# A change to a kernel

A Trainium2 kernel in Tile for eight cores. Each change is traced through the code before it is run; then its result is given, and at the end why.

## The inputs

From the reference program:

~~~python
kernel_name = 'mk_audio_tower_d1_tok_audfeat2048_r4_d5baf7'
~~~

The reference program's inputs, by name, type and shape, before any split over the cores:

~~~text
x: bfloat16 [8, 750, 320]
L0_tok_ln_pre_g: bfloat16 [640]
L0_tok_ln_pre_b: bfloat16 [640]
L0_tok_router_w: bfloat16 [8, 640]
L0_tok_router_b: bfloat16 [8]
L0_tok_shared_w12: bfloat16 [256, 640]
L0_tok_shared_w3: bfloat16 [512, 128]
L0_tok_experts_w12: bfloat16 [8, 256, 640]
L0_tok_experts_w3: bfloat16 [8, 512, 128]
L0_tok_ln_post_g: bfloat16 [512]
L0_tok_ln_post_b: bfloat16 [512]
L0_attn_Wq: bfloat16 [2048, 512]
L0_attn_bq: bfloat16 [2048]
L0_attn_Wk: bfloat16 [512, 512]
L0_attn_bk: bfloat16 [512]
L0_attn_Wv: bfloat16 [512, 512]
L0_attn_bv: bfloat16 [512]
L0_attn_Wo: bfloat16 [512, 2048]
L0_ffn_gate_w: bfloat16 [8, 512]
L0_ffn_w_gate: bfloat16 [8, 512, 352]
L0_ffn_w_up: bfloat16 [8, 512, 352]
L0_ffn_w_down: bfloat16 [8, 352, 512]
L0_ffn_shgate_w: bfloat16 [512]
L0_ffn_shw_gate: bfloat16 [512, 704]
L0_ffn_shw_up: bfloat16 [512, 704]
L0_ffn_shw_down: bfloat16 [704, 512]
~~~

## The kernel

This version passes the check below. Lines that stand in the diff are not repeated here, as marked.

~~~python
# ... lines 1 to 4 stand in the diff
F32 = mybir.dt.float32
F16 = mybir.dt.float16
ACT = mybir.ActivationFunctionType
ALU = mybir.AluOpType
AX = mybir.AxisListType
T = 375
NT = [128, 128, 119]
E = 8
HF = 352
HS = 704
CAP = 128
NS = E * CAP
LIM = 128
def input_shard_spec():
    return {"x": (("core_a", "core_b", "hbm"), None, None)}
def kernel(tc, ins, outs):
    nc = tc.nc
    out = outs[0]
    x = ins["x"]
    with tc.sbuf_pool(name="w", bufs=1) as wp, tc.sbuf_pool(name="c", bufs=1) as cp, \
            tc.sbuf_pool(name="s", bufs=2) as sp, tc.psum_pool(name="ps", bufs=1) as psp, \
            tc.tile_pool(name="dram", bufs=1, space=bass.MemoryType.DRAM) as dp:
        def bank(tag, bufs, shape, dt):
            t = psp.tile([128, 512 if dt == F32 else 1024], dt, name=tag, tag=tag, bufs=bufs)
            f = 1
            for v in shape[1:]:
                f *= v
            t = t[0:shape[0], 0:f]
            return t.rearrange("p (a b) -> p a b", a=shape[1]) if len(shape) == 3 else t
        def mm(shape, dt=F32):
            return bank("mm", 4, shape, dt)
        def acct(shape, dt=F32):
            return bank("acc", 3, shape, dt)
        def sm(shape, dt=F32):
            return bank("sm", 1, shape, dt)
        aw = tc.alloc_tile_pool(name="aw", bufs=1)
        tp = tc.alloc_tile_pool(name="tok", bufs=1)
# ... lines 42 to 73 stand in the diff
        wvT = aw.tile([128, 4, 512], BF, name="wvT")
        wqT = aw.tile([128, 4, 2048], BF, name="wqT")
        woT = aw.tile([128, 16, 512], BF, name="woT")
        wgf = wp.tile([128, 4 * E * HF + 32], BF, name="wg")
        wuf = wp.tile([128, 4 * E * HF + 32], BF, name="wu")
        nc.vector.memset(wgf[:, 4 * E * HF:], 0.0)
        nc.vector.memset(wuf[:, 4 * E * HF:], 0.0)
        wg = wgf[:, 0:4 * E * HF].rearrange("p (k e h) -> p k e h", k=4, e=E)
        wu = wuf[:, 0:4 * E * HF].rearrange("p (k e h) -> p k e h", k=4, e=E)
        swg = wp.tile([128, 4, HS], BF, name="swg")
# ... lines 84 to 94 stand in the diff
        nc.sync.dma_start_transpose(out=wvT[:], in_=ins["L0_attn_Wv"][:, :])
        nc.sync.dma_start_transpose(out=wqT[:], in_=ins["L0_attn_Wq"][:, :])
        nc.sync.dma_start_transpose(out=woT[:], in_=ins["L0_attn_Wo"][:, :])
        nc.sync.dma_start(out=swg[:], in_=ins["L0_ffn_shw_gate"].rearrange("(k p) h -> p k h", p=128))
        nc.sync.dma_start(out=swu[:], in_=ins["L0_ffn_shw_up"].rearrange("(k p) h -> p k h", p=128))
        nc.sync.dma_start(out=swd[:, 0:5, :], in_=ins["L0_ffn_shw_down"][0:640, :].rearrange("(k p) h -> p k h", p=128))
        nc.sync.dma_start(out=swd[0:64, 5, :], in_=ins["L0_ffn_shw_down"][640:704, :])
        for k in range(4):
            nc.sync.dma_start(out=wg[:, k, :, :], in_=ins["L0_ffn_w_gate"][:, k * 128:(k + 1) * 128, :].rearrange("e p h -> p e h"))
            nc.sync.dma_start(out=wu[:, k, :, :], in_=ins["L0_ffn_w_up"][:, k * 128:(k + 1) * 128, :].rearrange("e p h -> p e h"))
        def stats(src_chunks, n, eps):
            st = sp.tile([128, len(src_chunks), 6], F32, name="st", bufs=3)
            for c, a in enumerate(src_chunks):
                nc.vector.bn_stats(out=st[:n, c, :], in_=a)
# ... lines 109 to 159 stand in the diff
        nc.scalar.copy(rwT[:], p[:])
        rgb = cp.tile([128, 2, 5, 8], F32, name="rgb")
        rg = cp.tile([128, 5, 32], BF, name="rg")
        for v in range(2):
            nc.gpsimd.tensor_tensor(out=rgb[:, v], in0=rwT[:], in1=colv[:, v * 5:v * 5 + 5].unsqueeze(2).to_broadcast([128, 5, 8]), op=ALU.mult)
            nc.gpsimd.tensor_copy(rg[:, :, v * 16:v * 16 + 8], rgb[:, v])
            nc.gpsimd.tensor_tensor(out=rg[:, :, v * 16 + 8:v * 16 + 16], in0=rgb[:, v], in1=rg[:, :, v * 16:v * 16 + 8], op=ALU.subtract)
        xT = tp.tile([128, 5, 384], BF, name="xT", tag="xa")
        for k in range(5):
            p = mm([128, 384], BF)
            for i in range(3):
                nc.tensor.transpose(p[:, i * 128:(i + 1) * 128], xt[:, i, k * 128:(k + 1) * 128], idb[:])
            nc.scalar.copy(xT[:, k, :], p[:])
        pr = sm([128, 4, 32])
# ... lines 174 to 183 stand in the diff
                nc.tensor.transpose(p[:, i * 128:(i + 1) * 128], n16[:, i, k * 128:(k + 1) * 128], idh[:])
            if k % 2 == 0:
                nc.scalar.activation(out=nxT[:, k, :], in_=p[:], func=ACT.Identity, scale=colv[:, k:k + 1], bias=colv[:, 5 + k:6 + k])
# ... lines 187 to 208 stand in the diff
        nc.scalar.activation(out=ex[:], in_=ex[:], func=ACT.Exp)
        nc.vector.tensor_tensor(out=mk[:], in0=lg[:], in1=mx[:, :, 1:2].to_broadcast([128, 3, 8]), op=ALU.is_ge)
        nc.vector.tensor_reduce(out=z[:], in_=ex[:], axis=AX.X, op=ALU.add)
        nc.vector.tensor_mul(ex[:], ex[:], mk[:])
# ... lines 213 to 219 stand in the diff
            g = mm([128, T])
            u = mm([128, T])
            for k in range(5):
# ... lines 223 to 238 stand in the diff
        lT = cp.tile([128, 4, 384], F16, name="lT")
        sk = cp.tile([128, 3, 512], BF, name="sk")
        nc.gpsimd.memset(sk[96:128, 2, :], 0.0)
        va = cp.tile([128, 3, 4, 130], BF, name="va")
        nc.gpsimd.memset(va[:, :, :, 128:130], 1.0)
        h = cp.tile([128, 3, 512], F32, name="h", tag="hn")
        def w3_stage(i):
            n = NT[i]
            acc = acct([128, 512])
            for q, e in enumerate(order):
                nc.tensor.matmul(acc[:n, :], lhsT=actT[:, e, i * 128:i * 128 + n], rhs=w3T[:, 0, e * 512:(e + 1) * 512],
                                 start=q == 0, stop=q == 8)
            mv, rs = stats([acc[:n, :]], n, 1e-6)
            nc.vector.scalar_tensor_tensor(out=h[:n, i, :], in0=acc[:n, :], scalar=mv[:n, 0:1], in1=pg[:n, :],
                                           op0=ALU.subtract, op1=ALU.mult)
# ... lines 254 to 260 stand in the diff
            for k in range(4):
# ... lines 262 to 279 stand in the diff
            kv_stage(i)
        tp.release()
        wdp = tc.alloc_tile_pool(name="wdp", bufs=1)
        tp2 = tc.alloc_tile_pool(name="att", bufs=1)
        wd = wdp.tile([128, E, 3, 512], BF, name="wd")
        for j in range(2):
            nc.sync.dma_start(out=wd[:, :, j, :], in_=ins["L0_ffn_w_down"][:, j * 128:(j + 1) * 128, :].rearrange("e p h -> p e h"))
        nc.sync.dma_start(out=wd[0:96, :, 2, :], in_=ins["L0_ffn_w_down"][:, 256:352, :].rearrange("e p h -> p e h"))
        attT = tp2.tile([128, 16, 384], BF, name="attT")
        sqT = tp2.tile([128, 8, T], BF, name="sqT")
        kv = cp.tile([128, 4, 130], BF, name="kv")
        def kv_group(g):
            pkv = acct([128, 130])
            for i in range(3):
                n = NT[i]
                nc.tensor.matmul(pkv[:], lhsT=sk[:n, i, g * 128:(g + 1) * 128], rhs=va[:n, i, g, :], start=i == 0, stop=i == 2)
            nc.vector.tensor_copy(kv[:, g, :], pkv[:])
        def q_head(hh):
            pq = mm([128, T])
            for k in range(4):
                nc.tensor.matmul(pq[:], lhsT=wqT[:, k, hh * 128:(hh + 1) * 128], rhs=lT[:, k, 0:T], start=k == 0, stop=k == 3)
            eq = sp.tile([128, T], BF, name="eq")
            nc.scalar.activation(out=eq[:], in_=pq[:], func=ACT.Relu, scale=-1.0, bias=nbq[:, hh:hh + 1])
            nc.scalar.activation(out=eq[:], in_=eq[:], func=ACT.Exp, scale=-1.0)
            nc.vector.scalar_tensor_tensor(out=sqT[:, hh % 8, :], in0=pq[:], scalar=bq1[:, hh:hh + 1], in1=eq[:], op0=ALU.add, op1=ALU.max)
        def att_group(g, i):
            n = NT[i]
            pn = sm([128, 4])
            for j in range(4):
                hh = g * 4 + j
                nc.tensor.matmul(pn[:n, j:j + 1], lhsT=sqT[:, hh % 8, i * 128:i * 128 + n], rhs=kv[:, g, 128:129], start=True, stop=True)
            rn = sp.tile([128, 4], F32, name="rn", bufs=3)
            nc.vector.tensor_scalar_add(rn[:n], pn[:n], 1e-6)
            nc.vector.reciprocal(rn[:n], rn[:n])
            po = acct([128, 4, 128])
            for j in range(4):
                hh = g * 4 + j
                nc.tensor.matmul(po[:n, j, :], lhsT=sqT[:, hh % 8, i * 128:i * 128 + n], rhs=kv[:, g, 0:128], start=True, stop=True)
            if n < 128:
                at = tp2.tile([128, 512], BF, name="at2", bufs=2)
                nc.gpsimd.memset(at[96:128, :], 0.0)
            else:
                at = tp2.tile([128, 512], BF, name="at", bufs=3)
            nc.vector.tensor_mul(at[:n, :].rearrange("p (j e) -> p j e", j=4), po[:n],
                                 rn[:n].unsqueeze(2).to_broadcast([n, 4, 128]))
            nc.sync.dma_start_transpose(out=attT[:, g * 4:(g + 1) * 4, i * 128:(i + 1) * 128], in_=at[:])
        for g in range(4):
            q_head(g * 4)
            q_head(g * 4 + 1)
            if g == 0:
                for gg in range(4):
                    kv_group(gg)
            else:
                att_group(g - 1, 0)
            q_head(g * 4 + 2)
            if g > 0:
                att_group(g - 1, 1)
# ... lines 337 to 372 stand in the diff
            nc.vector.tensor_sub(l2lo[:n, :], l2n[:n, :], l2[:n, i, :])
            return l2lo
        def l2_stage(i, l2lo):
            n = NT[i]
            p = mm([128, 4, 128], F16)
            for k in range(4):
                nc.tensor.transpose(p[:, k, :], l2[:, i, k * 128:(k + 1) * 128], idh[:])
            nc.scalar.copy(l2T[:, :, i * 128:(i + 1) * 128], p[:])
            p = mm([128, 4, 128], F16)
            for k in range(4):
                nc.tensor.transpose(p[:, k, :], l2lo[:, k * 128:(k + 1) * 128], idh[:])
            loT = sp.tile([128, 4, 128], F16, name="loT", bufs=2)
            nc.vector.tensor_copy(loT[:], p[:])
            pl = sm([128, 9])
            for k in range(4):
# ... lines 388 to 431 stand in the diff
            g = mm([128, t1 - t0])
            u = mm([128, t1 - t0])
            for k in range(4):
                nc.tensor.matmul(g[:m], lhsT=swg[:, k, sl], rhs=l2T[:, k, t0:t1], start=k == 0, stop=k == 3)
            for k in range(4):
                nc.tensor.matmul(u[:m], lhsT=swu[:, k, sl], rhs=l2T[:, k, t0:t1], start=k == 0, stop=k == 3)
            s = sp.tile([128, 384], BF, name="s", bufs=3)
            nc.scalar.activation(out=s[:m, 0:t1 - t0], in_=g[:m], func=ACT.Silu)
            nc.vector.tensor_mul(shT[:m, j, t0:t1], s[:m, 0:t1 - t0], u[:m])
        for j in range(6):
            shared_gu(j, 0, 256)
            if j == 2:
                l2_stage(2, lo2)
        for j in range(6):
            shared_gu(j, 256, T)
        pt = sm([128, 8])
        for j in range(3):
            nc.tensor.matmul(pt[:], lhsT=ones[:NT[j], :], rhs=msk[:NT[j], j, :], start=j == 0, stop=j == 2)
        cnt = cp.tile([128, 1], F32, name="cnt")
        cnti = cp.tile([128, 1], mybir.dt.int32, name="cnti")
        nc.vector.tensor_reduce(out=cnt[:], in_=pt[:], axis=AX.X, op=ALU.max)
        nc.vector.tensor_copy(cnti[:], cnt[:])
        def shared_down(i):
            n = NT[i]
            acc = acct([128, 512])
            for j in range(6):
# ... lines 458 to 465 stand in the diff
            for (dst, wf) in ((g, wgf), (u, wuf)):
                for j in range(3):
                    for k in range(4):
                        c = (k * E + e) * HF + j * 128
                        nc.tensor.matmul(dst[:, j * 128:(j + 1) * 128], lhsT=wf[:, c:c + 128], rhs=xgT[:, k, e * CAP:(e + 1) * CAP],
                                         start=k == 0, stop=k == 3)
            s = sp.tile([128, 384], BF, name="s", bufs=3)
            nc.scalar.activation(out=s[:], in_=g[:], func=ACT.Silu)
            a = sp.tile([128, 384], BF, name="a", bufs=3)
            nc.vector.tensor_mul(a[:], s[:], u[:])
            return a
        def expert_down(e, a):
            y = acct([128, 512])
            for j in range(3):
                m = min(128, HF - j * 128)
                nc.tensor.matmul(y[:], lhsT=a[:m, j * 128:(j + 1) * 128], rhs=wd[:m, e, j, :], start=j == 0, stop=j == 2)
            ys = sp.tile([128, 512], BF, name="ys", bufs=3)
            if e % 2 == 0:
                nc.scalar.copy(ys[:], y[:])
            else:
                nc.vector.tensor_copy(ys[:], y[:])
            nc.sync.dma_start(out=yd[e * CAP:(e + 1) * CAP, :], in_=ys[:])
        prev = None
        for e in range(E):
            a = expert_gu(e)
            if prev is not None:
                expert_down(e - 1, prev)
            prev = a
        shared_down(0)
        expert_down(E - 1, prev)
        shared_down(1)
        shared_down(2)
        for i in range(3):
            n = NT[i]
# ... lines 500 to 506 stand in the diff
            fw = sp.tile([128, 2], F32, name="fw")
            fo = sp.tile([128, 2, 8], F32, name="fo")
# ... lines 509 to 522 stand in the diff
                    m = min(128, HF - j * 128)
                    sl = slice(j * 128, j * 128 + m)
                    g = mm([128, T])
                    u = mm([128, T])
                    for k in range(4):
                        nc.tensor.matmul(g[:m], lhsT=wg[:, k, e, sl], rhs=l2T[:, k, 0:T], start=k == 0, stop=k == 3)
                    for k in range(4):
# ... lines 530 to 536 stand in the diff
                    nc.scalar.activation(out=s[:m, 0:T], in_=g[:m], func=ACT.Silu)
                    a = sp.tile([128, 384], BF, name="a", bufs=3)
                    nc.vector.tensor_mul(a[:m, 0:T], s[:m, 0:T], u[:m])
                    nc.vector.tensor_mul(a[:m, 0:T], a[:m, 0:T], cbs[:m])
                    for i in range(3):
                        n = NT[i]
                        nc.tensor.matmul(acc[i][:n, :], lhsT=a[:m, i * 128:i * 128 + n], rhs=wd[:m, e, j, :],
                                         start=e == 0 and j == 0, stop=e == E - 1 and j == 2)
            for i in range(3):
                n = NT[i]
                nc.vector.tensor_add(h2[:n, i, :], acc[i][:n, :], h2[:n, i, :])
# ... lines 548 to 565 stand in the diff
~~~

## The check

Each version is built for the chip and then run in the instruction-level simulator with its race detector on. The run must end, and the outputs must be finite and agree with the reference within bounds. A version can fail by a data race, a semaphore race, a deadlock, NaN or inf, wrong values, a read of memory that it has not written, or a refusal by the build. The simulator fills memory that was never written with NaN and refuses most reads of bytes that still belong to an earlier tile. Tile gives a tile its slot at its first write; tiles of one tag take their slots in the order in which the code first writes them, while other ready work may be reordered; a deadlock over slots is found when the kernel is built.

## Change 1, to the kernel above

~~~diff
--- before.py
+++ after.py
@@ -1,4 +1,4 @@
-from concourse import mybir
+from concourse import libnrt, mybir
 import concourse.bass as bass
 from concourse.masks import make_identity
 BF = mybir.dt.bfloat16
@@ -42,32 +42,28 @@
         idb = cp.tile([128, 128], BF, name="idb")
         make_identity(nc, idb[:])
         idh = cp.tile([128, 128], F16, name="idh")
-        nc.gpsimd.tensor_copy(idh[:], idb[:])
+        nc.vector.tensor_copy(idh[:], idb[:])
         mhalf = cp.tile([128, 1], F32, name="mhalf")
-        nc.gpsimd.memset(mhalf[:], -0.5)
+        nc.vector.memset(mhalf[:], -0.5)
         ones = cp.tile([128, 128], BF, name="ones")
         nc.vector.memset(ones[:], 1.0)
         xt = tp.tile([128, 3, 640], BF, name="xt")
-        nc.vector.memset(xt[96:128, 2, :], 0.0)
         xr = x[0].rearrange("(t two) d -> t (two d)", two=2)
         nc.sync.dma_start(out=xt[:, 0, :], in_=xr[0:128, :])
-        nc.scalar.dma_start(out=xt[:, 1, :], in_=xr[128:256, :])
+        nc.sync.dma_start(out=xt[:, 1, :], in_=xr[128:256, :])
         nc.sync.dma_start(out=xt[0:119, 2, :], in_=xr[256:375, :])
-        rows = cp.tile([26, 128], BF, name="rows")
+        nc.sync.dma_start(out=xt[119:128, 2, :], in_=xr[0:9, :])
+        rows = cp.tile([10, 128], BF, name="rows")
+        rowb = cp.tile([16, 128], BF, name="rowb")
+        rw = cp.tile([8, 640], BF, name="rw")
+        rb_bc = cp.tile([128, 8], BF, name="rb_bc")
+        gw = cp.tile([9, 512], BF, name="gw")
+        pg = cp.tile([128, 512], BF, name="pg")
+        pb = cp.tile([128, 512], BF, name="pb")
+        bkv = cp.tile([1, 1024], BF, name="bkv")
         nc.scalar.dma_start(out=rows[0:5, :], in_=ins["L0_tok_ln_pre_g"].rearrange("(k p) -> k p", p=128))
         nc.scalar.dma_start(out=rows[5:10, :], in_=ins["L0_tok_ln_pre_b"].rearrange("(k p) -> k p", p=128))
-        nc.scalar.dma_start(out=rows[10:26, :], in_=ins["L0_attn_bq"].rearrange("(k p) -> k p", p=128))
-        rw = cp.tile([8, 640], BF, name="rw")
         nc.scalar.dma_start(out=rw[:], in_=ins["L0_tok_router_w"][:, :])
-        rb_bc = cp.tile([128, 8], BF, name="rb_bc")
-        nc.scalar.dma_start(out=rb_bc[:], in_=ins["L0_tok_router_b"][:].partition_broadcast(128))
-        gw = cp.tile([9, 512], BF, name="gw")
-        nc.scalar.dma_start(out=gw[0:8, :], in_=ins["L0_ffn_gate_w"][:, :])
-        nc.scalar.dma_start(out=gw[8:9, :], in_=ins["L0_ffn_shgate_w"][:].unsqueeze(0))
-        pg = cp.tile([128, 512], BF, name="pg")
-        pb = cp.tile([128, 512], BF, name="pb")
-        bk = cp.tile([128, 512], BF, name="bk")
-        bv = cp.tile([128, 512], BF, name="bv")
         w12T = tp.tile([128, 5, 9 * 256], BF, name="w12T")
         w3T = tp.tile([128, 1, 9 * 512], BF, name="w3T")
         wkT = aw.tile([128, 4, 512], BF, name="wkT")
@@ -84,11 +80,17 @@
         swu = wp.tile([128, 4, HS], BF, name="swu")
         swd = wp.tile([128, 6, 512], BF, name="swd")
         nc.sync.dma_start_transpose(out=w12T[:, :, 2048:2304], in_=ins["L0_tok_shared_w12"][:, :])
+        nc.sync.dma_start(out=rb_bc[:], in_=ins["L0_tok_router_b"][:].partition_broadcast(128))
         w12f = ins["L0_tok_experts_w12"].rearrange("e r d -> (e r) d")
         for e in range(0, E, 2):
             nc.sync.dma_start_transpose(out=w12T[:, :, e * 256:(e + 2) * 256], in_=w12f[e * 256:(e + 2) * 256, :])
-        for t_, n_ in ((pg, "L0_tok_ln_post_g"), (pb, "L0_tok_ln_post_b"), (bk, "L0_attn_bk"), (bv, "L0_attn_bv")):
+        for t_, n_ in ((pg, "L0_tok_ln_post_g"), (pb, "L0_tok_ln_post_b")):
             nc.sync.dma_start(out=t_[:], in_=ins[n_][:].partition_broadcast(128))
+        nc.sync.dma_start(out=bkv[:, 0:512], in_=ins["L0_attn_bk"][:].unsqueeze(0))
+        nc.sync.dma_start(out=bkv[:, 512:1024], in_=ins["L0_attn_bv"][:].unsqueeze(0))
+        nc.sync.dma_start(out=rowb[:], in_=ins["L0_attn_bq"].rearrange("(k p) -> k p", p=128))
+        nc.sync.dma_start(out=gw[0:8, :], in_=ins["L0_ffn_gate_w"][:, :])
+        nc.sync.dma_start(out=gw[8:9, :], in_=ins["L0_ffn_shgate_w"][:].unsqueeze(0))
         nc.sync.dma_start_transpose(out=w3T[:, :, 4096:4608], in_=ins["L0_tok_shared_w3"][:, :])
         nc.sync.dma_start_transpose(out=w3T[:, :, 0:4096], in_=ins["L0_tok_experts_w3"].rearrange("e o h -> (e o) h"))
         nc.sync.dma_start_transpose(out=wkT[:], in_=ins["L0_attn_Wk"][:, :])
@@ -109,51 +111,48 @@
             mv = sp.tile([128, 2], F32, name="mv", bufs=3)
             nc.vector.bn_aggr(out=mv[:n, :], in_=st[:n])
             rs = sp.tile([128, 1], F32, name="rs", bufs=3)
-            nc.gpsimd.tensor_scalar_add(rs[:n], mv[:n, 1:2], eps)
+            nc.vector.tensor_scalar_add(rs[:n], mv[:n, 1:2], eps)
             nc.gpsimd.tensor_tensor(out=rs[:n], in0=rs[:n], in1=mhalf[:n], op=ALU.pow)
             return mv, rs
         def normalize(dst, src, mv, rs, n):
             nc.vector.tensor_scalar(out=dst, in0=src, scalar1=mv[:n, 0:1], scalar2=rs[:n, 0:1],
                                     op0=ALU.subtract, op1=ALU.mult)
-        colv = cp.tile([128, 26], F32, name="colv")
+        def normalize_act(dst, src, mv, rs, n):
+            nm = sp.tile([128, 1], F32, name="nm", bufs=3)
+            nc.vector.scalar_tensor_tensor(out=nm[:n], in0=mv[:n, 0:1], scalar=-1.0, in1=rs[:n], op0=ALU.mult, op1=ALU.mult)
+            nc.scalar.activation(out=dst, in_=src, func=ACT.Identity, scale=rs[:n, 0:1], bias=nm[:n, 0:1])
+        colv = cp.tile([128, 10], F32, name="colv")
         bq1 = cp.tile([128, 16], F32, name="bq1")
         nbq = cp.tile([128, 16], F32, name="nbq")
         rwT = cp.tile([128, 5, 8], BF, name="rwT")
         gwT = cp.tile([128, 4, 9], BF, name="gwT")
         nxT = tp.tile([128, 5, 384], F16, name="nxT")
         n16 = cp.tile([128, 3, 640], F16, name="n16", tag="hn")
-        combT = cp.tile([9, 2, 384], F16, name="combT")
+        combT = cp.tile([16, 384], F16, name="combT")
         ln = cp.tile([128, 3, 512], F16, name="ln")
-        sel = cp.tile([9, 9, 128], BF, name="sel")
-        nmean = cp.tile([128, 3], F32, name="nmean")
-        rstd = cp.tile([128, 3], F32, name="rstd")
+        sel = cp.tile([16, 8, 128], BF, name="sel")
         c1 = cp.tile([128, 8], F32, name="c1")
         c0 = cp.tile([128, 8], F32, name="c0")
         prs = cp.tile([128, 4, 32], F32, name="prs")
+        mvs, rss = [], []
         for i in range(3):
             mv, rs = stats([xt[:, i, 0:320], xt[:, i, 320:640]], 128, 1e-6)
             normalize(n16[:, i, :], xt[:, i, :], mv, rs, 128)
-            nc.gpsimd.tensor_scalar_mul(nmean[:, i:i + 1], mv[:, 0:1], -1.0)
-            nc.gpsimd.tensor_copy(rstd[:, i:i + 1], rs[:])
-        nc.gpsimd.memset(sel[:], 1.0)
-        nc.gpsimd.affine_select(out=sel[:], in_=sel[:], compare_op=ALU.is_equal, fill=0.0, base=0,
-                                pattern=[[-1, 9], [0, 128]], channel_multiplier=1)
-        nc.gpsimd.memset(ln[96:128, 2, :], 0.0)
+            mvs.append(mv)
+            rss.append(rs)
         tri = cp.tile([128, 128], BF, name="tri")
         nc.gpsimd.affine_select(out=tri[:], in_=ones[:], compare_op=ALU.is_gt, fill=0.0, base=0,
                                 pattern=[[1, 128]], channel_multiplier=-1)
         iota8 = cp.tile([128, 8], F32, name="iota8")
         nc.gpsimd.iota(iota8[:], pattern=[[1, 8]], base=0, channel_multiplier=0, allow_small_or_imprecise_dtypes=True)
         zt = sp.tile([128, 512], F16, name="zt", tag="l2lo", bufs=3)
-        nc.gpsimd.memset(zt[:], 0.0)
+        nc.vector.memset(zt[:], 0.0)
         xg = dp.tile([NS, 512], F16, name="xg")
         yd = dp.tile([NS, 512], BF, name="yd")
-        nc.gpsimd.dma_start(out=xg[:].rearrange("(s p) d -> p s d", p=128), in_=zt[:].unsqueeze(1).to_broadcast([128, 8, 512]))
-        p = mm([128, 26], BF)
-        nc.tensor.transpose(p[:], rows[:], idb[0:26, 0:26])
+        nc.sync.dma_start(out=xg[:].rearrange("(s p) d -> p s d", p=128), in_=zt[:].unsqueeze(1).to_broadcast([128, 8, 512]))
+        p = mm([128, 10], BF)
+        nc.tensor.transpose(p[:], rows[:], idb[0:10, 0:10])
         nc.scalar.copy(colv[:], p[:])
-        nc.gpsimd.tensor_scalar_add(bq1[:], colv[:, 10:26], 1.0)
-        nc.gpsimd.tensor_scalar_mul(nbq[:], colv[:, 10:26], -1.0)
         p = mm([128, 5, 8], BF)
         for k in range(5):
             nc.tensor.transpose(p[:, k, :], rw[:, k * 128:(k + 1) * 128], idb[0:8, 0:8])
@@ -174,10 +173,6 @@
         for i in range(4):
             for k in range(5):
                 nc.tensor.matmul(pr[:, i, :], lhsT=xT[:, k, i * 128:(i + 1) * 128] if i < 3 else ones[:], rhs=rg[:, k, :], start=k == 0, stop=k == 4)
-        p = mm([128, 4, 10], BF)
-        for k in range(4):
-            nc.tensor.transpose(p[:, k, 0:9], gw[:, k * 128:(k + 1) * 128], idb[0:9, 0:9])
-        nc.scalar.copy(gwT[:], p[:, :, 0:9])
         for k in range(5):
             p = acct([128, 384], F16)
             for i in range(3):
@@ -187,22 +182,21 @@
             else:
                 nc.vector.tensor_scalar(out=nxT[:, k, :], in0=p[:], scalar1=colv[:, k:k + 1], scalar2=colv[:, 5 + k:6 + k],
                                         op0=ALU.mult, op1=ALU.add)
-        lgm = cp.tile([128, 3, 8], F32, name="lgm")
         lg = cp.tile([128, 3, 8], F32, name="lg")
         mx = cp.tile([128, 3, 8], F32, name="mx")
         ex = cp.tile([128, 3, 8], F32, name="ex")
         mk = cp.tile([128, 3, 8], F32, name="mk")
         z = cp.tile([128, 3], F32, name="z")
         d = cp.tile([128, 3], F32, name="d")
-        comb = cp.tile([128, 3, 8], F16, name="comb")
+        comb = cp.tile([128, 3, 16], F16, name="comb")
         nc.vector.tensor_copy(prs[:], pr[:])
         nc.vector.tensor_add(lg[:], prs[:, 0:3, 0:8], prs[:, 0:3, 8:16])
-        nc.vector.tensor_add(c1[:], prs[:, 3, 0:8], prs[:, 3, 8:16])
+        nc.vector.scalar_tensor_tensor(out=c1[:], in0=prs[:, 3, 0:8], scalar=-1.0, in1=prs[:, 3, 8:16], op0=ALU.mult, op1=ALU.subtract)
         nc.vector.tensor_add(c0[:], prs[:, 3, 16:24], prs[:, 3, 24:32])
         nc.vector.tensor_add(c0[:], c0[:], rb_bc[:])
         for i in range(3):
-            nc.vector.scalar_tensor_tensor(out=lg[:, i, :], in0=c1[:], scalar=nmean[:, i:i + 1], in1=lg[:, i, :], op0=ALU.mult, op1=ALU.add)
-            nc.vector.scalar_tensor_tensor(out=lg[:, i, :], in0=lg[:, i, :], scalar=rstd[:, i:i + 1], in1=c0[:], op0=ALU.mult, op1=ALU.add)
+            nc.vector.scalar_tensor_tensor(out=lg[:, i, :], in0=c1[:], scalar=mvs[i][:, 0:1], in1=lg[:, i, :], op0=ALU.mult, op1=ALU.add)
+            nc.vector.scalar_tensor_tensor(out=lg[:, i, :], in0=lg[:, i, :], scalar=rss[i][:, 0:1], in1=c0[:], op0=ALU.mult, op1=ALU.add)
         for i in range(3):
             nc.vector.max(out=mx[:, i, :], in_=lg[:, i, :])
         nc.vector.tensor_sub(ex[:], lg[:], mx[:, :, 0:1].to_broadcast([128, 3, 8]))
@@ -213,7 +207,11 @@
         nc.vector.tensor_reduce(out=d[:], in_=ex[:], axis=AX.X, op=ALU.add)
         nc.vector.scalar_tensor_tensor(out=d[:], in0=z[:], scalar=1e-20, in1=d[:], op0=ALU.mult, op1=ALU.add)
         nc.vector.reciprocal(d[:], d[:])
-        nc.vector.tensor_mul(comb[:], ex[:], d[:].unsqueeze(2).to_broadcast([128, 3, 8]))
+        nc.vector.tensor_mul(ex[:], ex[:], d[:].unsqueeze(2).to_broadcast([128, 3, 8]))
+        nc.vector.tensor_copy(comb[:, :, 0:8], ex[:])
+        nc.vector.tensor_sub(comb[:, :, 8:16], ex[:], comb[:, :, 0:8])
+        nc.scalar.copy(sel[:], idb[0:16, 0:8].unsqueeze(2).to_broadcast([16, 8, 128]))
+        nc.vector.tensor_add(sel[:], sel[:], idb[0:16, 8:16].unsqueeze(2).to_broadcast([16, 8, 128]))
         actT = tp.tile([128, 9, 384], F16, name="actT", tag="xa")
         order = [8] + list(range(8))
         for q, e in enumerate(order):
@@ -223,16 +221,26 @@
                 nc.tensor.matmul(g[:], lhsT=w12T[:, k, e * 256:e * 256 + 128], rhs=nxT[:, k, 0:T], start=k == 0, stop=k == 4)
             for k in range(5):
                 nc.tensor.matmul(u[:], lhsT=w12T[:, k, e * 256 + 128:e * 256 + 256], rhs=nxT[:, k, 0:T], start=k == 0, stop=k == 4)
+            if q == 4:
+                p = sm([128, 16], BF)
+                nc.tensor.transpose(p[:], rowb[:], idb[0:16, 0:16])
+                nc.vector.tensor_scalar_add(bq1[:], p[:], 1.0)
+                nc.vector.tensor_scalar_mul(nbq[:], p[:], -1.0)
+            if q == 5:
+                p = sm([128, 4, 10], BF)
+                for k in range(4):
+                    nc.tensor.transpose(p[:, k, 0:9], gw[:, k * 128:(k + 1) * 128], idb[0:9, 0:9])
+                nc.vector.tensor_copy(gwT[:], p[:, :, 0:9])
             if q == 1:
-                pc = sm([8, 384], F16)
+                pc = sm([16, 384], F16)
                 for i in range(3):
                     nc.tensor.transpose(pc[:, i * 128:(i + 1) * 128], comb[:, i, :], idh[:])
-                nc.vector.tensor_copy(combT[0:8, 0, :], pc[:])
-            s = sp.tile([128, T], F16, name="st_", bufs=3)
+                nc.vector.tensor_copy(combT[:], pc[:])
+            s = sp.tile([128, T], F32, name="st_", bufs=2)
             nc.scalar.activation(out=s[:], in_=g[:], func=ACT.Silu)
             if e < 8:
                 cb = acct([128, T])
-                nc.tensor.matmul(cb[:], lhsT=sel[0:8, e, :], rhs=combT[0:8, 0, 0:T], start=True, stop=True)
+                nc.tensor.matmul(cb[:], lhsT=sel[:, e, :], rhs=combT[:, 0:T], start=True, stop=True)
                 nc.vector.tensor_mul(s[:], s[:], cb[:])
             nc.vector.tensor_mul(actT[:, e, 0:T], s[:], u[:])
         tiles = list(range(3))
@@ -254,7 +262,7 @@
             nc.vector.scalar_tensor_tensor(out=h[:n, i, :], in0=h[:n, i, :], scalar=rs[:n, 0:1], in1=pb[:n, :],
                                            op0=ALU.mult, op1=ALU.add)
             mv, rs = stats([h[:n, i, :]], n, 1e-5)
-            normalize(ln[:n, i, :], h[:n, i, :], mv, rs, n)
+            normalize_act(ln[:n, i, :], h[:n, i, :], mv, rs, n)
         def kv_stage(i):
             n = NT[i]
             p = mm([128, 4, 128], F16)
@@ -262,18 +270,16 @@
                 nc.tensor.transpose(p[:, k, :], ln[:, i, k * 128:(k + 1) * 128], idh[:])
             nc.scalar.copy(lT[:, :, i * 128:(i + 1) * 128], p[:])
             pk = mm([128, 512])
-            for k in range(4):
-                nc.tensor.matmul(pk[:n, :], lhsT=lT[:, k, i * 128:i * 128 + n], rhs=wkT[:, k, :], start=k == 0, stop=k == 3)
             pv = mm([128, 512])
-            for k in range(4):
-                nc.tensor.matmul(pv[:n, :], lhsT=lT[:, k, i * 128:i * 128 + n], rhs=wvT[:, k, :], start=k == 0, stop=k == 3)
-            kp = sp.tile([128, 512], F32, name="kp")
-            nc.vector.tensor_add(kp[:n], pk[:n], bk[:n])
+            for c, (pp, wt) in enumerate(((pk, wkT), (pv, wvT))):
+                nc.tensor.matmul(pp[:n, :], lhsT=ones[0:1, 0:n], rhs=bkv[:, c * 512:(c + 1) * 512], start=True, stop=False)
+                for k in range(4):
+                    nc.tensor.matmul(pp[:n, :], lhsT=lT[:, k, i * 128:i * 128 + n], rhs=wt[:, k, :], start=False, stop=k == 3)
             ek = sp.tile([128, 512], BF, name="ek")
-            nc.scalar.activation(out=ek[:n], in_=kp[:n], func=ACT.Relu, scale=-1.0)
+            nc.scalar.activation(out=ek[:n], in_=pk[:n], func=ACT.Relu, scale=-1.0)
             nc.scalar.activation(out=ek[:n], in_=ek[:n], func=ACT.Exp, scale=-1.0)
-            nc.vector.tensor_add(va[:n, i, :, 0:128], pv[:n].rearrange("p (g e) -> p g e", g=4), bv[:n].rearrange("p (g e) -> p g e", g=4))
-            nc.vector.scalar_tensor_tensor(out=sk[:n, i, :], in0=kp[:n], scalar=1.0, in1=ek[:n], op0=ALU.add, op1=ALU.max)
+            nc.vector.scalar_tensor_tensor(out=sk[:n, i, :], in0=pk[:n], scalar=1.0, in1=ek[:n], op0=ALU.add, op1=ALU.max)
+            nc.scalar.copy(va[:n, i, :, 0:128], pv[:n].rearrange("p (g e) -> p g e", g=4))
         for i in tiles:
             w3_stage(i)
         for i in tiles:
@@ -337,36 +343,39 @@
             q_head(g * 4 + 3)
             if g > 0:
                 att_group(g - 1, 2)
-        for i in range(3):
-            att_group(3, i)
         h2 = h
         l2 = ln
         l2T = lT
-        hl = cp.tile([128, 3, 8], F32, name="hl")
         hm = cp.tile([128, 3, 8], F32, name="hm")
+        scat = []
+        base8 = cp.tile([1, 8], BF, name="base8")
+        nc.gpsimd.tensor_scalar_mul(base8[:], iota8[0:1, :], float(CAP))
+        lim8 = cp.tile([128, 8], F32, name="lim8")
+        nc.gpsimd.tensor_scalar(out=lim8[:], in0=iota8[:], scalar1=float(CAP), scalar2=float(LIM), op0=ALU.mult, op1=ALU.add)
+        ok2 = cp.tile([128, 3, 2], F32, name="ok2")
+        wk = cp.tile([128, 3, 2], F32, name="wk")
+        slotg = cp.tile([128, 3, 2], mybir.dt.uint32, name="slotg")
         hi8 = cp.tile([128, 3, 8], mybir.dt.uint32, name="hi8")
-        hif = cp.tile([128, 3, 2], F32, name="hif")
         oh = cp.tile([128, 3, 2, 8], F32, name="oh")
         msk = cp.tile([128, 3, 8], BF, name="msk")
         th = cp.tile([128, 3, 2], F32, name="th")
         tw = cp.tile([128, 3, 2], F32, name="tw")
         wts = cp.tile([128, 3, 3], F32, name="wts")
         op = cp.tile([128, 3, 2, 8], F32, name="op")
-        pk2 = cp.tile([128, 3, 2], F32, name="pk2")
-        ov = cp.tile([128, 3, 2], F32, name="ov")
+        ov = cp.tile([128, 3, 8], F32, name="ov")
         sl2 = cp.tile([128, 3, 2], F32, name="sl2")
         slot = cp.tile([128, 3, 2], mybir.dt.uint32, name="slot")
-        nc.gpsimd.memset(slot[:], 0)
-        def wo_stage(i):
-            n = NT[i]
-            pw = acct([128, 512])
-            for hh in range(16):
+        def wo_part(pw, i, h0, h1):
+            n = NT[i]
+            for hh in range(h0, h1):
                 nc.tensor.matmul(pw[:n], lhsT=attT[:, hh, i * 128:i * 128 + n], rhs=woT[:, hh, :], start=hh == 0, stop=hh == 15)
+        def wo_post(pw, i):
+            n = NT[i]
             nc.vector.tensor_add(h2[:n, i, :], pw[:n], h[:n, i, :])
             mv, rs = stats([h2[:n, i, :]], n, 1e-5)
+            normalize(l2[:n, i, :], h2[:n, i, :], mv, rs, n)
             l2n = sp.tile([128, 512], F32, name="kp")
-            normalize(l2n[:n, :], h2[:n, i, :], mv, rs, n)
-            nc.scalar.copy(l2[:n, i, :], l2n[:n, :])
+            normalize_act(l2n[:n, :], h2[:n, i, :], mv, rs, n)
             l2lo = sp.tile([128, 512], F16, name="l2lo", tag="l2lo", bufs=3)
             if n < 128:
                 nc.gpsimd.memset(l2lo[96:128, :], 0.0)
@@ -388,44 +397,54 @@
                 nc.tensor.matmul(pl[:], lhsT=l2T[:, k, i * 128:(i + 1) * 128], rhs=gwT[:, k, :], start=k == 0, stop=False)
             for k in range(4):
                 nc.tensor.matmul(pl[:], lhsT=loT[:, k, :], rhs=gwT[:, k, :], start=False, stop=k == 3)
-            nc.vector.tensor_copy(hl[:, i, :], pl[:, 0:8])
-            nc.vector.max(out=hm[:, i, :], in_=hl[:, i, :])
-            nc.vector.max_index(out=hi8[:, i, :], in_max=hm[:, i, :], in_values=hl[:, i, :])
-            nc.vector.tensor_copy(hif[:, i, :], hi8[:, i, 0:2])
+            nc.vector.max(out=hm[:, i, :], in_=pl[:, 0:8])
+            nc.vector.max_index(out=hi8[:, i, :], in_max=hm[:, i, :], in_values=pl[:, 0:8])
+            nc.scalar.activation(out=tw[:, i, 1:2], in_=pl[:, 8:9], func=ACT.Tanh, scale=0.5)
             nc.vector.tensor_tensor(out=oh[:, i], in0=iota8[:].unsqueeze(1).to_broadcast([128, 2, 8]),
-                                    in1=hif[:, i, :].unsqueeze(2).to_broadcast([128, 2, 8]), op=ALU.is_equal)
+                                    in1=hi8[:, i, 0:2].unsqueeze(2).to_broadcast([128, 2, 8]), op=ALU.is_equal)
             nc.vector.tensor_add(msk[:, i, :], oh[:, i, 0, :], oh[:, i, 1, :])
+            pp = sm([128, 8])
+            nc.tensor.matmul(pp[:], lhsT=ones[0:1, :], rhs=base8[0:1, :], start=True, stop=False)
+            for j in range(i):
+                nc.tensor.matmul(pp[:], lhsT=ones[:], rhs=msk[:, j, :], start=False, stop=False)
+            nc.tensor.matmul(pp[:], lhsT=tri[:n, :], rhs=msk[:n, i, :], start=False, stop=True)
+            nc.vector.tensor_tensor(out=ov[:, i, :], in0=pp[:], in1=lim8[:], op=ALU.is_ge)
+            nc.vector.scalar_tensor_tensor(out=ov[:, i, :], in0=ov[:, i, :], scalar=4096.0, in1=pp[:], op0=ALU.mult, op1=ALU.add)
+            nc.vector.tensor_tensor(out=op[:, i], in0=oh[:, i], in1=ov[:, i, :].unsqueeze(1).to_broadcast([128, 2, 8]), op=ALU.mult)
+            nc.vector.tensor_reduce(out=sl2[:, i, :], in_=op[:, i], axis=AX.X, op=ALU.add)
+            nc.vector.tensor_copy(slot[:, i, :], sl2[:, i, :])
+            for k in range(2):
+                scat.append(nc.gpsimd.indirect_dma_start(
+                    out=xg[:], out_offset=bass.IndirectOffsetOnAxis(ap=slot[:n, i, k:k + 1], axis=0),
+                    in_=l2[:n, i, :], in_offset=None, bounds_check=NS - 1, oob_is_err=False))
             nc.vector.tensor_sub(th[:, i, 0:1], hm[:, i, 0:1], hm[:, i, 1:2])
-            nc.vector.tensor_copy(th[:, i, 1:2], pl[:, 8:9])
-            nc.scalar.activation(out=tw[:, i, :], in_=th[:, i, :], func=ACT.Tanh, scale=0.5)
+            nc.scalar.activation(out=tw[:, i, 0:1], in_=th[:, i, 0:1], func=ACT.Tanh, scale=0.5)
             nc.gpsimd.tensor_scalar(out=wts[:, i, 0:1], in0=tw[:, i, 0:1], scalar1=0.5, scalar2=0.5, op0=ALU.mult, op1=ALU.add)
             nc.gpsimd.tensor_scalar(out=wts[:, i, 1:2], in0=tw[:, i, 0:1], scalar1=-0.5, scalar2=0.5, op0=ALU.mult, op1=ALU.add)
             nc.gpsimd.tensor_scalar(out=wts[:, i, 2:3], in0=tw[:, i, 1:2], scalar1=0.5, scalar2=0.5, op0=ALU.mult, op1=ALU.add)
-            pp = sm([128, 8])
-            for j in range(i):
-                nc.tensor.matmul(pp[:], lhsT=ones[:], rhs=msk[:, j, :], start=j == 0, stop=False)
-            nc.tensor.matmul(pp[:], lhsT=tri[:n, :], rhs=msk[:n, i, :], start=i == 0, stop=True)
-            nc.vector.tensor_tensor(out=op[:, i], in0=oh[:, i], in1=pp[:].unsqueeze(1).to_broadcast([128, 2, 8]), op=ALU.mult)
-            nc.vector.tensor_reduce(out=pk2[:, i, :], in_=op[:, i], axis=AX.X, op=ALU.add)
-            nc.vector.scalar_tensor_tensor(out=sl2[:, i, :], in0=hif[:, i, :], scalar=float(CAP), in1=pk2[:, i, :], op0=ALU.mult, op1=ALU.add)
-            nc.vector.tensor_scalar(out=ov[:, i, :], in0=pk2[:, i, :], scalar1=float(LIM), scalar2=4096.0, op0=ALU.is_ge, op1=ALU.mult)
-            nc.vector.tensor_add(slot[:, i, :], sl2[:, i, :], ov[:, i, :])
-            for k in range(2):
-                ins_ = nc.gpsimd.indirect_dma_start(
-                    out=xg[:], out_offset=bass.IndirectOffsetOnAxis(ap=slot[:n, i, k:k + 1], axis=0),
-                    in_=l2[:n, i, :], in_offset=None, bounds_check=NS - 1, oob_is_err=False)
-                tc.add_to_no_dep_group("scatter", ins_.ins)
-        lo0 = wo_stage(0)
-        lo1 = wo_stage(1)
+            nc.gpsimd.tensor_scalar(out=ok2[:, i, :], in0=sl2[:, i, :], scalar1=4096.0, scalar2=None, op0=ALU.is_lt)
+            nc.gpsimd.tensor_tensor(out=wk[:, i, :], in0=wts[:, i, 0:2], in1=ok2[:, i, :], op=ALU.mult)
+            nc.gpsimd.tensor_scalar(out=slotg[:, i, :], in0=sl2[:, i, :], scalar1=float(NS - 1), scalar2=None, op0=ALU.min)
+        pw = [mm([128, 512]) for i in range(3)]
+        wo_part(pw[0], 0, 0, 8)
+        for i in range(3):
+            att_group(3, i)
+        wo_part(pw[0], 0, 8, 12)
+        wo_part(pw[1], 1, 0, 12)
+        wo_part(pw[0], 0, 12, 16)
+        lo0 = wo_post(pw[0], 0)
+        wo_part(pw[1], 1, 12, 16)
+        lo1 = wo_post(pw[1], 1)
+        wo_part(pw[2], 2, 0, 8)
         l2_stage(0, lo0)
-        lo2 = wo_stage(2)
+        wo_part(pw[2], 2, 8, 16)
+        lo2 = wo_post(pw[2], 2)
         l2_stage(1, lo1)
         tp2.release()
         f2 = tc.alloc_tile_pool(name="ffn", bufs=1)
         shT = f2.tile([128, 6, 384], BF, name="shT")
         xgT = f2.tile([128, 4, NS], F16, name="xgT")
         yg = f2.tile([128, 6, 512], BF, name="yg")
-        nc.gpsimd.memset(yg[:], 0.0)
         def shared_gu(j, t0, t1):
             m = min(128, HS - j * 128)
             sl = slice(j * 128, j * 128 + m)
@@ -458,8 +477,13 @@
                 m = min(128, HS - j * 128)
                 nc.tensor.matmul(acc[:n, :], lhsT=shT[:m, j, i * 128:i * 128 + n], rhs=swd[:m, j, :], start=j == 0, stop=j == 5)
             nc.vector.scalar_tensor_tensor(out=h2[:n, i, :], in0=acc[:n, :], scalar=wts[:n, i, 2:3], in1=h2[:n, i, :], op0=ALU.mult, op1=ALU.add)
+        for a_ in range(6):
+            for b_ in range(a_):
+                tc.declare_no_dep(scat[a_].ins, scat[b_].ins, reason="every token has a slot of its own")
         for e in range(0, E, 2):
-            nc.sync.dma_start_transpose(out=xgT[:, :, e * CAP:(e + 2) * CAP], in_=xg[e * CAP:(e + 2) * CAP, :])
+            ld = nc.sync.dma_start_transpose(out=xgT[:, :, e * CAP:(e + 2) * CAP], in_=xg[e * CAP:(e + 2) * CAP, :])
+            for a_ in range(6):
+                tc.add_manual_dep(ld.ins, scat[a_].ins.name, mybir.DependencyInfo(mybir.DependencyClass.Sync, mybir.DependencyReason.DATA), reason="gathered rows")
         def expert_gu(e):
             g = mm([128, 384])
             u = mm([128, 384])
@@ -500,7 +524,7 @@
             for k in range(2):
                 nc.gpsimd.indirect_dma_start(
                     out=yg[:n, i * 2 + k, :], out_offset=None, in_=yd[:],
-                    in_offset=bass.IndirectOffsetOnAxis(ap=slot[:n, i, k:k + 1], axis=0), bounds_check=NS - 1, oob_is_err=False)
+                    in_offset=bass.IndirectOffsetOnAxis(ap=slotg[:n, i, k:k + 1], axis=0), bounds_check=NS - 1, oob_is_err=False)
         over = nc.values_load(cnti[0:1, 0:1], min_val=0, max_val=T)
         with tc.If(over > LIM):
             fc = sp.tile([128, 3, 8], F16, name="fc", bufs=1)
@@ -509,14 +533,14 @@
             nc.vector.memset(fc[96:128, 2, :], 0.0)
             for i in range(3):
                 n = NT[i]
-                nc.vector.tensor_scalar(out=fw[:n], in0=pk2[:n, i, :], scalar1=float(LIM), scalar2=None, op0=ALU.is_ge)
+                nc.vector.tensor_scalar(out=fw[:n], in0=sl2[:n, i, :], scalar1=4096.0, scalar2=None, op0=ALU.is_ge)
                 nc.vector.tensor_mul(fw[:n], fw[:n], wts[:n, i, 0:2])
                 nc.vector.tensor_tensor(out=fo[:n], in0=oh[:n, i], in1=fw[:n].unsqueeze(2).to_broadcast([n, 2, 8]), op=ALU.mult)
                 nc.vector.tensor_add(fc[:n, i, :], fo[:n, 0, :], fo[:n, 1, :])
             pc = sm([8, 384], F16)
             for i in range(3):
                 nc.tensor.transpose(pc[:, i * 128:(i + 1) * 128], fc[:, i, :], idh[:])
-            nc.vector.tensor_copy(combT[0:8, 1, :], pc[:])
+            nc.vector.tensor_copy(combT[0:8, :], pc[:])
             acc = [acct([128, 512]) for i in range(3)]
             for e in range(E):
                 for j in range(3):
@@ -530,7 +554,7 @@
                         nc.tensor.matmul(u[:m], lhsT=wu[:, k, e, sl], rhs=l2T[:, k, 0:T], start=k == 0, stop=k == 3)
                     if j == 0:
                         cb = sm([128, T])
-                        nc.tensor.matmul(cb[:], lhsT=sel[0:8, e, :], rhs=combT[0:8, 1, 0:T], start=True, stop=True)
+                        nc.tensor.matmul(cb[:], lhsT=sel[0:8, e, :], rhs=combT[0:8, 0:T], start=True, stop=True)
                         cbs = sp.tile([128, T], BF, name="cbs")
                         nc.scalar.copy(cbs[:], cb[:])
                     s = sp.tile([128, 384], BF, name="s", bufs=3)
@@ -548,18 +572,33 @@
         mine = sk
         for i in range(3):
             n = NT[i]
-            nc.vector.scalar_tensor_tensor(out=h2[:n, i, :], in0=yg[:n, i * 2, :], scalar=wts[:n, i, 0:1], in1=h2[:n, i, :], op0=ALU.mult, op1=ALU.add)
-            nc.vector.scalar_tensor_tensor(out=mine[:n, i, :], in0=yg[:n, i * 2 + 1, :], scalar=wts[:n, i, 1:2], in1=h2[:n, i, :], op0=ALU.mult, op1=ALU.add)
+            nc.vector.scalar_tensor_tensor(out=h2[:n, i, :], in0=yg[:n, i * 2, :], scalar=wk[:n, i, 0:1], in1=h2[:n, i, :], op0=ALU.mult, op1=ALU.add)
+            nc.vector.scalar_tensor_tensor(out=mine[:n, i, :], in0=yg[:n, i * 2 + 1, :], scalar=wk[:n, i, 1:2], in1=h2[:n, i, :], op0=ALU.mult, op1=ALU.add)
         f2.release()
         wdp.release()
         aw.release()
         f3 = tc.alloc_tile_pool(name="fin", bufs=1)
         every = [f3.tile([128, 8, 512], BF, name=f"every{i}") for i in range(3)]
-        for i in range(3):
-            n = NT[i]
-            with tc.collective(replica_groups=[list(range(8))], shared_outs=[every[i][:]], sems=1) as cc:
-                (recv,) = cc.sems
-                inc = cc.remote_dma_broadcast_einops(every[i][:], mine[:, i, :], remote_sem=recv, repeat="R p f -> S p R f")
-                cc.wait_inc(recv, inc, acquire=[every[i][:]])
-            nc.sync.dma_start(out=out[:, i * 128:i * 128 + n, :].rearrange("b t d -> t b d"), in_=every[i][:n, :, :])
+        inv = {libnrt.physical_to_logical_core_id(p, 0): p for p in range(128)}
+        every_aps = [t[:] for t in every]
+        for i in range(3):
+            n = NT[i]
+            nc.sync.dma_start(out=out[0, i * 128:i * 128 + n, :], in_=mine[:n, i, :])
+        with tc.collective(replica_groups=[list(range(8))], shared_outs=every_aps, sems=3) as cc:
+            for arm in tc.SwitchCoreId([mybir.EngineType.Pool], n=128):
+                r = arm.logical % 8
+                root = inv[arm.logical - r]
+                to = libnrt.PhysicalAddress.from_phys(root)
+                for i in range(3):
+                    if r > 0:
+                        cc.remote_dma(every[i][:, r, :], mine[:, i, :], remote_sem=cc.sems[i], pid=to.pnc, routing_id=to.rid,
+                                      dma_engine_mask=libnrt.get_dma_mask_from_physical(arm.pa.phys, root))
+                if r == 0:
+                    cc.wait_entry_barrier(synchronizes=every_aps)
+                    for i in range(3):
+                        inc = sum(bin(libnrt.get_dma_mask_from_physical(inv[arm.logical + v], root)).count("1") for v in range(1, 8))
+                        cc.wait_inc(cc.sems[i], inc, acquire=[every[i][:]])
+        for i in range(3):
+            n = NT[i]
+            nc.sync.dma_start(out=out[1:8, i * 128:i * 128 + n, :].rearrange("b t d -> t b d"), in_=every[i][:n, 1:8, :])
         f3.release()
~~~

### Trace

1. The diff in order:
 - `libnrt` is imported. `idh`, `mhalf` and `zt` fills move to the vector engine. `xt` rows 119:128 of chunk 2 come from `xr[0:9]` instead of a memset.
 - `rows` shrinks to 10, `rowb` holds `bq`, and `bkv` [1, 1024] replaces `bk`/`bv`. Loads move to sync.
 - `normalize_act` is new. `nmean`/`rstd` give way to `mvs`/`rss`.
 - The `sel` memset and affine_select go, and so does `nc.gpsimd.memset(ln[96:128, 2, :], 0.0)`.
 - `comb`, `combT` and `sel` become 16 wide (high and low halves). `rowb` and `gw` transposes move into the loop at q = 4 and 5, tag `sm`.
 - kv_stage adds its bias by a one-row matmul.
 - wo is cut into parts with three live `mm` banks. Slots come from `pp` with `base8` and `lim8`. `slotg`, `ok2` and `wk` are new, and the `slot` and `yg` memsets go.
 - Scatters are declared independent, and the loads of `xgT` get manual deps.
 - The broadcast becomes a gather to a root core, with `out[0]` from `mine` and `out[1:8]` from `every`.

2. Lists `mvs`, `rss`: are the tiles still held when read? Tags `mv` and `rs` have bufs=3 and three trips fill them. The fourth tile is first written in `w3_stage`, after the logits lines in the code. Tile then waits for those readers. Algebra: `c1` is now minus the column sum, multiplied by the mean and added, which equals the old sum times `nmean`. It agrees.

3. `sel`: `idb[0:16, 0:8]` gives one at p = e, and `idb[0:16, 8:16]` adds one at p = e + 8. With `comb[..., 0:8]` high and 8:16 low, the 16-row matmul sums both halves. The overflow branch uses `sel[0:8]` and `combT[0:8, :]`, overwritten after the main loop's readers. Closed.

4. kv bias: `lhsT=ones[0:1, 0:n]`, K = 1, start=True, then four k with start=False and stop at k = 3. One group per bank (`pk`, `pv` are separate `mm` tiles). By the Trainium skill's PSUM page the first matmul clears the bank over the quadrants written; n = 119 covers all four, as do the later ones. Good.

5. Removed `ln` memset. `ln` is `cp.tile([128, 3, 512], F16, name="ln")`, bufs=1, its own tag. Who writes it now? `w3_stage(i)` through `normalize_act(ln[:n, i, :], h[:n, i, :], mv, rs, n)`: i = 0 writes rows 0:128, i = 1 rows 0:128, i = 2 rows 0:119. Later `l2 = ln` is written by `normalize(l2[:n, i, :], ...)`, again 0:119. No printed line writes `ln[119:128, 2, :]`, and every left-out region of the listing stands in the diff, so none is hidden.

 Who reads it? `nc.tensor.transpose(p[:, k, :], ln[:, i, k * 128:(k + 1) * 128], idh[:])` takes all 128 partitions. At i = 2, k = 0 the operand spans partitions 0..127, so partitions 119..127 hold bytes never written under this name: NaN, or remains of nothing legal. `l2_stage(2)` repeats the full read with `l2[:, i, ...]`.

6. Could the read be harmless in effect? Were the transpose pure movement, the bad values would land in `lT` columns 375:384, while `pk` uses `i * 128 + n` = 375 and q_head uses 0:T = 375. In `l2_stage` the `pl` rows 119:128 would be bad, yet `slot[:n]`, `msk[:n]` and `h2[:n]` cut them off. As the skill's TensorE page puts it, a transpose is a matmul against identity with a transpose mode; whether NaN spreads across a column there, the Trainium skill does not say. The read of unwritten memory stands regardless.

7. `xt` by contrast: rows 0:119 and 119:128 of chunk 2 are both loaded, so its transposes and 128-row stats read real bytes. `l2lo` and `at2` keep their 96:128 memsets, `sk` too. Only `ln` lost its cover without a substitute.

8. `yg` without memset: `slotg = min(sl2, 1023)`, so every row `:n` is in bounds and written. Each of the 8 × 128 rows of `yd` is stored by `expert_down`. `wk` multiplies overflow weights by zero. Rows of `yg` beyond n are not read. Closed.

9. Slot values: `base8` is 0, 128, ..., 896, exact in bf16. `pp` = 128e + rank; `lim8` = 128e + 128. Overflow adds 4096, which exceeds 1023, so the scatter skips it. Distinct tokens of an expert have distinct ranks, so the six scatters touch disjoint rows and `declare_no_dep` matches that. The zero fill of `xg` through `zt` remains a tracked write before them; the explicit deps name all six scatters for each load.

10. PSUM slots: `pw` takes three of four `mm` banks. `att_group(3, i)` needs `sm` and `acc` only. `l2_stage(0)` first writes `mm` while at most `pw[1]` and `pw[2]` are live with `pw[0]` read out, leaving two. `pl` is read by max, max_index and tanh before `pp` takes the single `sm` slot. No cycle.

11. The gather: on r > 0 the core sends `mine` and nothing local fills its `every[i]`. Yet `nc.sync.dma_start(out=out[1:8, ...], in_=every[i][:n, 1:8, :])` stands outside the switch and runs on all eight cores. On cores 1..7 that DMA reads bytes no one writes. Whether `shared_outs` marks them written or only the root's output is compared is not printed. On the root, slots 1..7 arrive from seven senders with `wait_inc` per i, before the stores; `out[0]` is `mine`.

12. Weighing: step 5 occurs on every core and every schedule, at the third trip of kv_stage, long before the gather. Step 11 is a second doubt of the same kind. The remaining risk to this forecast is that the transpose's padding rows go unflagged, with step 6 keeping them off the output. The expected first failure is a read of unwritten rows 119..127 of `ln`.

Verdict before the run: it reads memory that it has not written, or goes out of bounds (chance of passing: 17 in 100).

### Result

The version produced NaN or inf.

~~~text
concourse.bass_interp.WorkerFailure: Worker process crashed during simulation: 1 (exit code 1), 2 (exit code 1), 3 (exit code 1), 4 (exit code 1), 5 (exit code 1), 6 (exit code 1), 7 (exit code 1), 8 (exit code 1)
Worker 1 raised bass_rust.NonfiniteError: mm_672 has 4608 nan elements, 7.03125%
(The other workers' errors are in this exception's `raised`, and on stderr.)
~~~

## Trying a fix

Step 5 found it. `mm_672` is likely the F16 transpose output `p` of `kv_stage(2)`: 9 unwritten rows of `ln` times 4 blocks times 128 partitions gives 4608, which is 7.03125% of 128 × 512. One fill of these rows also covers the `l2` alias.

~~~diff
--- before.py
+++ after.py
@@ -131,4 +131,5 @@
         combT = cp.tile([16, 384], F16, name="combT")
         ln = cp.tile([128, 3, 512], F16, name="ln")
+        nc.vector.memset(ln[96:128, 2, :], 0.0)
         sel = cp.tile([16, 8, 128], BF, name="sel")
         c1 = cp.tile([128, 8], F32, name="c1")
~~~

Rows 119 to 127 of chunk 2 become zero and stay so, since both normalizations write only `:n`; rows 96 to 118 are overwritten under a tracked dependency. The fill adds no tile and no space. The remaining risk is a fault hidden so far: `every` slots 1 to 7 are stored on the non-root cores without having been filled there, and the scatter and gather paths have not yet been reached. Chance of passing: 73 in 100.

The patched version read memory that it had not written, or went out of bounds.

~~~text
concourse.bass_interp.WorkerFailure: Worker process crashed during simulation: 7 (exit code 1)
Worker 7 raised RuntimeError: Attempt to read data for sbuf tensor every0_2366 (id: 284) accessed memory that's potentially conflicting with
- wkT_143 (line 69, id: 21)
- wvT_144 (line 70, id: 22)
~~~

### A second try, on top of the first

The run shows the first fault gone and another that it hid, the one that step 11 doubted. Worker 7 reads `every0`, whose bytes still belong to `wkT` and `wvT`, tiles of the released pool `aw`. Senders write slots 1 to 7 only at `root`, the core with `r == 0`; with `r > 0` an arm only sends `mine`. The store into `out[1:8]` stands after the switch, so a sender also reads its own `every[i]`, which nothing there has written. Here `wait_inc` executes nothing and fills nothing. The change from a broadcast to a gather set this off. A repair can give these tiles a local write on every core. A fill before the collective does that, leaves the gather as it is and covers all three tiles.

~~~diff
--- before.py
+++ after.py
@@ -583,4 +583,6 @@
         inv = {libnrt.physical_to_logical_core_id(p, 0): p for p in range(128)}
         every_aps = [t[:] for t in every]
+        for t in every:
+            nc.vector.memset(t[:], 0.0)
         for i in range(3):
             n = NT[i]
~~~

Each core now writes all of `every[i]` before it reads slots 1 to 7, so the bytes no longer belong to `wkT` and `wvT`, and senders store finite zeros. The new risk lies at the root: its fill must come before the arrivals. Both touch buffers named in `shared_outs`, so the entry signal should follow the fill. It also remains open whether only the root's output is compared, as the gather requires. Chance of passing: 77 in 100.

The patched version passed the check.

The run confirms both causes and, with zeros in `out[1:8]` on the senders, suggests that only the root's rows are compared; the patched version was not run on a chip. The patch cures both reads, but also fills `every` on the root, whose own reads needed no fill, an order before the arrivals that the gather lacked. Keeping the stores to the root is another place to mend. The fill of `ln` did not pass alone; the fill of `every` was not run without it.

## Why change 1 failed

Two rules decide the case, and both come from the check: memory that was never written is NaN, and most reads of bytes that still belong to an earlier tile are refused. `nc.gpsimd.memset(ln[96:128, 2, :], 0.0)` protected the full-height transposes, since the later writers stop at `:n`. The old `remote_dma_broadcast_einops` filled `every[i]` on each core before its store. The gather fills slots at the root alone, and a name in `shared_outs` gives a sender's buffer no local write.

The padding rows 119 to 127 of chunk 2 of `ln` become columns 375 to 383 of `lT`. `pk`, `pv`, `q_head` and `shared_gu` stop at 375, and the router rows from 119 on are cut off by `[:n]`. So these columns reach no output by themselves, and what a leftover NaN does inside a transpose on a chip stays open.

The trace in hindsight. The forecast named the right fault for change 1, but not the kind of failure reported first: the verdict said a read of unwritten memory, and the run said NaN or inf. Step 5 decided it, and step 12 named the source, while the message reported its product. Step 6 left open whether NaN spreads across a column; the count fits 36 columns and no more in the simulator. On a chip that stays open.

Step 11 named a second doubt, the store of `every[i][:n, 1:8, :]` on cores that receive nothing. The run of change 1 could not test it, because all eight workers crashed first. The first try's run bore it out, with the kind of failure that the verdict had named. It also answered part of what step 11 left open: `shared_outs` does not make a sender's buffer readable. The patched version, whose senders store zeros there, passed.

To carry over. When a change drops a memset of padding rows, list the rows that every remaining writer covers for the short last tile, then look for a full 128-partition read such as a transpose, even when later slices discard the padding. When a broadcast becomes a gather, ask the same of each core: which reads of the receive buffer still run where nothing arrives?
